# A change to a kernel

A Trainium2 kernel in raw Bass. Each change is traced through the code before it is run; then its result is given, and at the end why.

## The inputs

From the reference program:

~~~python
kernel_name = 'mk_gps_d1_gnn_r16_01db31'
~~~

The reference program's inputs, by name, type and shape:

~~~text
x: float32 [3125, 256]
src: int32 [53125]
dst: int32 [53125]
edge_weight: float32 [53125]
L0_gnn_W: float32 [256, 256]
L0_gnn_b: float32 [256]
L0_mix_Wq: float32 [256, 256]
L0_mix_Wk: float32 [256, 256]
L0_mix_Wv: float32 [256, 256]
L0_mix_Wm: float32 [256, 256]
L0_mix_W1: float32 [512, 512]
L0_mix_W2: float32 [512, 256]
L0_mix_g1: float32 [256]
L0_mix_b1: float32 [256]
L0_mix_g2: float32 [256]
L0_mix_b2: float32 [256]
L0_ffn_gate_w: float32 [256, 16]
L0_ffn_gate_b: float32 [16]
L0_ffn_w1: float32 [16, 256, 512]
L0_ffn_w2: float32 [16, 256, 512]
L0_ffn_w3: float32 [16, 512, 256]
~~~

## The kernel

This version passes the check below. Parts that the changes do not touch are left out, as marked.

~~~python
from contextlib import ExitStack
import concourse.bass as bass
from concourse import mybir
ALU = mybir.AluOpType
ACT = mybir.ActivationFunctionType
F32 = mybir.dt.float32
BF16 = mybir.dt.bfloat16
I32 = mybir.dt.int32
AX = mybir.AxisListType.X
DVE = (mybir.EngineType.DVE,)
PE = (mybir.EngineType.PE,)
SP = (mybir.EngineType.SP,)
P = 128
U = 5
# ... lines 15 to 17 left out
def gps_layer(nc, x, src, dst, edge_weight, gnn_W, gnn_b, Wq, Wk, Wv, Wm, W1, W2, g1, b1, g2, b2,
              gate_w, gate_b, ew1, ew2, ew3, out):
    N, C = x.shape
    KC = C // P
    NT = -(-N // P)
# ... lines 23 to 47 stand in the diff
    EH = ew1.shape[2]
    EHC = EH // P
    ETILES = (2 * N + NE * (P - 1)) // P
# ... lines 51 to 58 stand in the diff
    with ExitStack() as ctx:
        def sb(name, shape, dt=F32):
            return ctx.enter_context(nc.sbuf_tensor(name, shape, dt))
        def sem(name):
            return ctx.enter_context(nc.semaphore(name))
        xnT = sb("xnT", [P, KC, NT * P])
        agg = sb("agg", [P, NT, C])
        arena = sb("arena", [P, 2 * GT * C])
        rows = [arena[:, h * GT * C:(h + 1) * GT * C].rearrange("p (t c) -> p t c", c=C) for h in range(2)]
# ... lines 68 to 81 stand in the diff
        w2 = sb("w2", [P, HC, C])
        gw = sb("gw", [P, KC, NE])
# ... lines 84 to 110 stand in the diff
        in_tile = sb("in_tile", [P, CH, GT])
        record = [sb(f"record{k}", [P, CH, FIELDS, GT]) for k in range(2)]
        in_slot = [sb(f"in_slot{k}", [P, CH, P]) for k in range(2)]
# ... lines 114 to 118 left out
        start_i = sb("start_i", [1, 3, CROSS], I32)
        bin_of = [sb(f"bin_of{h}", [1, GT], I32) for h in range(2)]
        cross_row = [sb(f"cross_row{h}", [1, CROSS], I32) for h in range(2)]
# ... lines 122 to 130 stand in the diff
                at[0] = start
            a = arena[:, at[0]:at[0] + slots_ * width].rearrange("p (s c) -> p s c", c=width)
# ... lines 133 to 154 left out
        e_end = at[0] + (WS - 1) * slot_size
        e_x = e_space[:, slot_size:slot_size + WS * C].rearrange("p (s c) -> p s c", c=C)
        assert e_end + NT * P <= 2 * GT * C
# ... lines 158 to 168 stand in the diff
            n = 1
            for s in shape:
# ... lines 171 to 177 left out
        bank = [psum[:, i * 512:(i + 1) * 512] for i in range(8)]
# ... lines 179 to 181 left out
        edges_padded, edges_loaded, weights_loaded, first_weights, zero_pad = sem("edges_padded"), sem("edges_loaded"), sem("weights_loaded"), sem("first_weights"), sem("zero_pad")
        consts_ready, var_ready, std_ready, xn_ready, y_stored = sem("consts_ready"), sem("var_ready"), sem("std_ready"), sem("xn_ready"), [sem(f"y_stored{h}") for h in range(2)]
        x_loaded = [sem(f"x_loaded{i}") for i in range(TURNS)]
        gnn_turned, gnnT_ready = sem("gnn_turned"), sem("gnnT_ready")
        xn_turned, xnT_kept, ky_made, y_kept, k_exp, k_ready = sem("xn_turned"), sem("xnT_kept"), sem("ky_made"), sem("y_kept"), sem("k_exp"), sem("k_ready")
# ... lines 187 to 194 stand in the diff
        ring_mm, ring_n1, ring_n1T, ring_n1T_sb = sem("ring_mm"), sem("ring_n1"), sem("ring_n1T"), sem("ring_n1T_sb")
        ring_h, ring_h_sb, ring_h2, ring_h2_read = sem("ring_h"), sem("ring_h_sb"), sem("ring_h2"), sem("ring_h2_read")
        ring_x1 = sem("ring_x1")
        ring_n3, n3_stored, ring_n3T, ring_n3T_sb, ring_gate, logits_made = sem("ring_n3"), sem("n3_stored"), sem("ring_n3T"), sem("ring_n3T_sb"), sem("ring_gate"), sem("logits_made")
        ring_var = [sem(f"ring_var{n}") for n in range(3)]
        ring_std = [sem(f"ring_std{n}") for n in range(3)]
        logits_neg, exp_ready, choice_counts, choice_prefix, slots_ready = sem("logits_neg"), sem("exp_ready"), sem("choice_counts"), sem("choice_prefix"), sem("slots_ready")
        etiles_made, row_numbers, tile_numbers = sem("etiles_made"), sem("row_numbers"), sem("tile_numbers")
        places_made, tokens_summed, tokens_ready = sem("places_made"), sem("tokens_summed"), sem("tokens_ready")
        e_weights = [sem(f"e_weights{s}") for s in range(WS)]
        e_rows = [sem(f"e_rows{s}") for s in range(WS)]
        e_turned, e_feat, e_h1, e_h2, e_silu, e_hidden, e_out, e_out_sb = (
            sem("e_turned"), sem("e_feat"), sem("e_h1"), sem("e_h2"), sem("e_silu"), sem("e_hidden"), sem("e_out"), sem("e_out_sb"))
        e_added = sem("e_added")
        x1_stored, gates_made, gates_summed, gates_ready, out_written = sem("x1_stored"), sem("gates_made"), sem("gates_summed"), sem("gates_ready"), sem("out_written")
# ... lines 210 to 212 left out
            return t + 1
        def tile_of(a, i, j):
# ... lines 215 to 232 stand in the diff
            sp.sem_inc(n3_stored, 16)
            def load_x(i):
                if i < TURNS - 1:
                    sp.dma_start(agg[:, i * U:(i + 1) * U, :], x_tiles[:, i * U:(i + 1) * U, :]).then_inc(x_loaded[i], 16)
                else:
                    sp.dma_start(agg[:, NT - U:NT - 1, :], x_tiles[:, NT - U:NT - 1, :]).then_inc(x_loaded[i], 16)
                    sp.wait_ge(zero_pad, 1)
                    sp.dma_start(agg[0:LAST, NT - 1, :], x[(NT - 1) * P:N, :]).then_inc(x_loaded[i], 16)
# ... lines 241 to 248 stand in the diff
            for a, b in ((gnn_raw[:, :, :], gnn_W), (wky[:, :, 0:C], Wk), (wv[:, :, :], Wv)):
                sp.dma_start(a, b.rearrange(chunks, p=P)).then_inc(first_weights, 16)
            for a, b in ((bias_row[:, 0, :], b2), (bias_row[:, 1, :], gnn_b)):
                sp.dma_start(a, b.rearrange("(a c) -> a c", a=1).to_broadcast([P, C])).then_inc(biases_loaded, 16)
# ... lines 253 to 257 left out
            for a, b in loads:
                sp.dma_start(a, b).then_inc(weights_loaded, 16)
            with nc.allow_non_contiguous_dma(reason="two short columns"):
                for k in range(KC):
                    sp.dma_start(g1c[:, k:k + 1], g1[k * P:(k + 1) * P].rearrange("(p a) -> p a", a=1)).then_inc(weights_loaded, 16)
                    sp.dma_start(b1c[:, k:k + 1], b1[k * P:(k + 1) * P].rearrange("(p a) -> p a", a=1)).then_inc(weights_loaded, 16)
            y_tiles = y_rows[0:(NT - 1) * P, :].rearrange("(t p) c -> p t c", p=P)
            for i in range(TURNS):
                sp.wait_ge(y_kept, (i + 1) * U)
# ... lines 267 to 288 left out
            def e_owner(q, s):
                return nc.values_load(owner[0:1, :].rearrange("p (a b) -> p a b", b=WS)[:, bass.ds(q, 1), s], engines=SP,
                                   min_val=0, max_val=NE - 1,
                                   skip_runtime_bounds_check_because="it is a minimum with NE - 1 of a count")
# ... lines 293 to 305 left out
            with sp.Fori(1, ETILES // WS) as q:
                for s in range(WS):
# ... lines 308 to 312 left out
                    sp.wait_ge(e_out, n - WS + 3)
# ... lines 314 to 317 left out
            sp.wait_ge(e_added, 16 * ETILES)
            sp.dma_start(out[0:body, :].rearrange("(p t) c -> p (t c)", p=P),
                         sum_rows[0:body, :].rearrange("(p t) c -> p (t c)", p=P)).then_inc(out_written, 16)
            sp.dma_start(out[body:N, :].rearrange(rest).rearrange("(a b) -> a b", a=16),
                         sum_rows[body:N, :].rearrange(rest).rearrange("(a b) -> a b", a=16)).then_inc(out_written, 16)
            sp.wait_ge(out_written, 32)
        @block.scalar
        def _(act):
            for s in (ring_qexp, ring_msgT_sb, ring_n1T_sb, ring_h_sb, ring_n3T_sb, *ring_std):
                act.sem_inc(s, U)
            act.sem_inc(e_silu, 2)
            act.wait_ge(consts_ready, 1)
            def x_roots(i):
                own = slice(i * U, (i + 1) * U)
# ... lines 332 to 344 stand in the diff
                    act.wait_ge(xn_turned, t + 1)
                    act.activation(xnT[:, :, t * P:(t + 1) * P], bank[j][:, 0:C].rearrange("p (k c) -> p k c", k=KC), ACT.Copy)\
# ... lines 347 to 350 left out
            act.activation(wky[:, :, C:2 * C], bank[6][:, :].rearrange("p (k n) -> p k n", k=KC), ACT.Copy).then_inc(gnnT_ready, 1)
            keep_turned(0)
            x_roots(2)
            slot_hot(0, 0)
# ... lines 355 to 362 stand in the diff
                    act.wait_ge(ky_made, t + 1)
                    if i >= 1:
# ... lines 365 to 368 left out
                    act.activation(y_ring[:, (i % 2) * U + j, :], bank[j][:, C:2 * C], ACT.Copy).then_inc(y_kept, 1)
                    act.drain()
                    act.activation(k_neg[:, j, :], k_neg[:, j, :], ACT.Exp, scale=-1.0).then_inc(k_exp, 1)
                if i + 1 < TURNS:
# ... lines 373 to 385 stand in the diff
                act.activation(neg[:, j, :], neg[:, j, :], ACT.Exp).then_inc(ring_qexp, 1)
            def copy_out(i, j, produced, b, to, done):
                act.wait_ge(produced, ready(i * U + j))
                act.nop(nofuse=True)
                act.activation(to, bank[b][:, 0:C], ACT.Copy).then_inc(done, 1)
# ... lines 391 to 396 left out
            def n1_turned(i, j):
                act.wait_ge(ring_n1T, ready(i * U + j))
                act.nop(nofuse=True)
                for k in range(KC):
                    last = act.activation(feat[:, j, k * P:(k + 1) * P], bank[j][:, k * P:(k + 1) * P], ACT.Identity,
                                          scale=g1c[:, k:k + 1], bias=b1c[:, k:k + 1])
# ... lines 403 to 438 left out
            act.activation(logits[:, :, :], logits[:, :, :], ACT.Exp).then_inc(exp_ready, 1)
            for c in range(2):
                act.wait_ge(etiles_made, c + 1)
                act.activation(numbered[:, c, :, 0, :], in_etile[:, c, :, :], ACT.Copy, scale=token[:, 0, 0:1]).then_inc(row_numbers, 1)
            act.preload_act_table(ACT.Silu)
            with act.Fori(0, ETILES // 2) as i:
                for h in range(2):
                    n = 2 * i + h
                    act.wait_ge(e_h1, n + 3)
                    act.wait_ge(e_hidden, n + 1)
                    act.nop(nofuse=True)
# ... lines 450 to 457 stand in the diff
            pool.memset(epsc[:, :], LN_EPS)
            pool.memset(ones[:, :], 1.0)
            pool.memset(ident[:, :], 0.0)
            pool.memset(before[:, :], 1.0)
            pool.memset(after[:, :], 1.0)
            pool.memset(valid[:, :], 1.0)
# ... lines 464 to 471 stand in the diff
            pool.affine_select(out=before[:, :], in_=before[:, :], compare_op=ALU.is_gt, fill=0.0, base=0,
                               pattern=[[1, P]], channel_multiplier=-1)
            pool.affine_select(out=after[:, :], in_=after[:, :], compare_op=ALU.is_gt, fill=0.0, base=0,
                               pattern=[[-1, P]], channel_multiplier=1)
            pool.affine_select(out=valid[:, NT - 1:NT], in_=valid[:, NT - 1:NT], compare_op=ALU.is_gt, fill=0.0, base=LAST,
                               pattern=[[0, 1]], channel_multiplier=-1)
# ... lines 478 to 484 stand in the diff
            pool.wait_ge(biases_loaded, 32)
            pool.tensor_tensor(bias_row[:, 0, :], bias_row[:, 0, :], bias_row[:, 1, :], ALU.add)
            for i in range(TURNS):
                own = slice(i * U, (i + 1) * U)
                pool.wait_ge(xn_ready, i + 1)
                pool.tensor_tensor(agg[:, own, :], agg[:, own, :], xn[:, own, :], ALU.add)
# ... lines 491 to 509 stand in the diff
                                   token[:, :, 1].unsqueeze(2).to_broadcast([P, NT, ETILES]), ALU.mult).then_inc(tile_numbers, 1)
            def e_gather(n):
                pool.indirect_dma_start(e_x[:, n % WS, :], None, n3_rows, bass.IndirectOffsetOnAxis(ap=token_of[:, n:n + 1], axis=0))\
                    .then_inc(e_rows[n % WS], 16)
            def e_add(n):
# ... lines 515 to 517 left out
                pool.indirect_dma_start(sum_rows, bass.IndirectOffsetOnAxis(ap=back_at[:, n:n + 1], axis=0), e_y[:, n % 2, :], None,
                                        compute_op=ALU.add).then_inc(e_added, 16)
            pool.wait_ge(tokens_ready, 1)
            pool.wait_ge(n3_stored, 16 + 16 * TURNS + 16)
            for n in range(WS):
                e_gather(n)
            pool.wait_ge(x1_stored, 16 * TURNS + 16)
# ... lines 525 to 531 left out
        def _(pe):
            for s in (ring_q, ring_att, ring_msgT, ring_mm, ring_n1T, ring_h, ring_h2, ring_n3T):
                pe.sem_inc(s, U)
            for s in (e_turned, e_h1, e_h2, e_out):
                pe.sem_inc(s, 2)
# ... lines 537 to 543 left out
                                     start=(k == 0), stop=(k == KC - 1))
                return last
# ... lines 546 to 553 stand in the diff
                pe.matmul(ends_col, count_end, ones[:, 0:1], start=True, stop=True).then_inc(prefix_ready, 1)
# ... lines 555 to 560 stand in the diff
                    last = pe.matmul(in_order, in_slot[k % 2][:, c, :], record[k % 2][:, c, :, :].rearrange("p f t -> p (f t)"),
                                     start=(k == 0 and c == 0), stop=(k == CHUNKS - 1 and c == CH - 1))
                last.then_inc(reordered, 1)
# ... lines 564 to 600 left out
            for i in range(TURNS):
# ... lines 602 to 607 left out
                if i + 1 < TURNS:
                    turn_xn(i + 1)
# ... lines 610 to 655 stand in the diff
                pe.nop(nofuse=True)
# ... lines 657 to 795 left out
            for s in range(WS):
# ... lines 797 to 800 left out
                e_down(q * WS + s, s)
        @block.vector
        def _(dve):
# ... lines 804 to 809 stand in the diff
                dve.wait_ge(x_loaded[i], 16 if i < TURNS - 1 else 32)
                for t in range(i * U, (i + 1) * U):
                    dve.bn_stats(x_stat[:, t, 0:6], agg[:, t, :])
# ... lines 813 to 816 left out
            def x_norm(i):
                dve.wait_ge(std_ready, i + 1)
                own = slice(i * U, (i + 1) * U)
# ... lines 820 to 825 left out
            def count_bins(g):
                dve.tensor_tensor(in_bin[:, :, :], edges_of(bin_f, g).unsqueeze(1).to_broadcast([P, BINS, GE]),
                                  iota[:, 0:BINS].unsqueeze(2).to_broadcast([P, BINS, GE]), ALU.is_equal)
                dve.drain()
                flat = in_bin[:, :, :].rearrange("p b c -> p (b c)")
# ... lines 831 to 836 stand in the diff
                dve.tensor_copy(ends[:, :], ends_col)
                dve.drain()
                dve.tensor_tensor(places, places, in_bin[:, :, :], ALU.mult)
                dve.tensor_scalar(meets[:, :], tile_start[:, :], ends[:, 0:1], None, ALU.is_ge)
                dve.drain()
                with nc.allow_low_precision(reason="each sum is one whole number and zeros"):
                    dve.tensor_reduce(place_i[:, 0, :], places.rearrange("p b c -> p c b"), AX, ALU.add)
                dve.drain()
                dve.tensor_scalar(place_i[:, 1, :], place_i[:, 0, :], 7, None, ALU.arith_shift_right)
                dve.tensor_scalar(place_i[:, 2, :], place_i[:, 0, :], P - 1, None, ALU.bitwise_and)
                dve.drain()
                dve.tensor_scalar(place_f[:, :], place_i[:, 2, :], -1.0, None, ALU.mult).then_inc(places_ready, 1)
            def make_records(g, k):
                own = slice(k * CH, (k + 1) * CH)
                dve.drain()
# ... lines 852 to 871 stand in the diff
                dve.scalar_tensor_tensor(node_in_bin[h][:, :], bins_of_tiles, -float(P), node[h][:, 0:GT], ALU.mult, ALU.add)
                dve.tensor_scalar(start_i[:, 1, :], start_i[:, 0, :], 7, None, ALU.arith_shift_right)
                dve.tensor_scalar(start_i[:, 2, :], start_i[:, 0, :], P - 1, None, ALU.bitwise_and)
                dve.drain()
                dve.tensor_scalar(start_i[:, 2, :], start_i[:, 2, :], 0.0, float(GT), ALU.is_equal, ALU.mult)
                dve.tensor_scalar(cross_row[h][:, :], start_i[:, 1, :], float(GT - 1), None, ALU.min)
                dve.drain()
                dve.tensor_tensor(cross_col[h][:, :], start_i[:, 1, :], start_i[:, 2, :], ALU.max)
                dve.drain().then_inc(list_ready, 1)
            def keys(i):
                for j in range(U):
# ... lines 883 to 886 left out
                    dve.scalar_tensor_tensor(keys_of[:, j, :], bank[j][:, 0:C], 0.0, k_neg[:, j, :], ALU.max, ALU.add).then_inc(k_ready, 1)
            x_stats(0)
            dve.wait_ge(edges_loaded, 96)
# ... lines 890 to 903 left out
            make_records(0, 0)
            make_records(0, 1)
# ... lines 906 to 917 stand in the diff
            make_records(1, 0)
            keys(2)
            make_records(1, 1)
# ... lines 921 to 998 stand in the diff
                        dve.wait_ge(ring_q, ready(i * U + j))
                        dve.nop(nofuse=True)
                        dve.tensor_scalar(neg[:, j, :], bank[j][:, 0:C], 0.0, None, ALU.min).then_inc(ring_qneg, 1)
                    if j >= 2:
# ... lines 1003 to 1005 left out
                        dve.scalar_tensor_tensor(wide[:, t, 0:C], bank[t][:, 0:C], 0.0, neg[:, t, :], ALU.max, ALU.add).then_inc(ring_qelu, 1)
# ... lines 1007 to 1096 left out
            pick, first, total = routing(NT), routing(NT), routing(NT)
# ... lines 1098 to 1276 left out
~~~

## The check

Each version is built for the chip and then run in the instruction-level simulator with its race detector on. The run must end, and the outputs must be finite and agree with the reference within bounds. A version can fail by a data race, a semaphore race, a deadlock, NaN or inf, wrong values, a read of memory that it has not written, or a refusal by the build. The simulator fills memory that was never written with NaN and refuses most reads of bytes that still belong to an earlier tile. The race detector takes semaphore waits and drains, with what follows from them, as order. Queue order serves between TensorE's matmuls and transposes, except in the row-tile case below; on another engine it does not order a compute instruction's write after an earlier compute instruction's read, whatever the distance. It also counts as data races, when nothing orders them, two engines on one PSUM bank and 32-partition quadrant, reads included; two matmuls from different row tiles of one tiling mode into one bank and quadrant; and two Pool instructions in which different Q7 cores both read or both write the same 16 partitions, the cores being counted from each operand's start partition. A wait on an engine's compute instruction covers its earlier compute instructions. Most reads of SBUF or PSUM bytes last written under another tensor's name are refused, padding included.

## Change 1, to the kernel above

~~~diff
--- before.py
+++ after.py
@@ -23,25 +23,24 @@
     LAST = N - (NT - 1) * P
     TURNS = NT // U
     E = src.shape[0]
-    NG = 13
-    COLS = -(-E // P)
-    GE = COLS // NG
+    NG = 10
+    GE = -(-E // (P * NG))
+    COLS = GE * NG
+    ALL_COLS = GE * (NG + 2)
+    FULL = E // COLS
+    REST = E - FULL * COLS
     GT = GE
-    LAST_ROW = E - (P - 1) * COLS
     BINS = NT
     CROSS = BINS - 1
-    STEPS = GT + CROSS
     FIELDS = 3
-    CH = 8
+    CH = 7
     CHUNKS = GE // CH
-    GC = 4
-    HOTS = 8
-    LEAD = 4
-    MLOAD = 16
-    PAIRS = CROSS // 2
-    EVICTS = GT + PAIRS
-    RING = 4
-    UNITS = GT // 2 + PAIRS
+    HB = 6
+    ROW_BATCHES = GT // HB
+    BATCHES = (GT + CROSS) // HB
+    UNITS = (GT + CROSS) // 2
+    RING = 6
+    NEVER = -1.0
     HID = W1.shape[1]
     HC = HID // P
     NE = gate_w.shape[1]
@@ -51,8 +50,8 @@
     HD = C // HEADS
     HPC = P // HD
     WS = 4
-    assert NT == U * TURNS and GE * NG == COLS and 0 < LAST_ROW <= COLS and ETILES % WS == 0
-    assert GE % CH == 0 and GT % GC == 0 and GT % MLOAD == 0 and CROSS % 2 == 0 and CROSS <= 32
+    assert NT == U * TURNS and NG % 2 == 0 and FULL < P and ETILES % WS == 0
+    assert GE % CH == 0 and GT % HB == 0 and CROSS % HB == 0 and HB % 2 == 0 and 2 * UNITS % RING == 0
     y_rows = nc.dram_tensor("y_rows", [N, C], F32).ap()
     n3_rows = nc.dram_tensor("n3_rows", [N, C], F32).ap()
     sum_rows = nc.dram_tensor("sum_rows", [N + P, C], F32).ap()
@@ -68,14 +67,14 @@
         xn = arena[:, 0:NT * C].rearrange("p (t c) -> p t c", c=C)
         ident = sb("ident", [P, P])
         iota = sb("iota", [P, P])
-        iota_all = sb("iota_all", [P, NT * P])
         before = sb("before", [P, P])
         after = sb("after", [P, P])
         ones = sb("ones", [P, P])
         valid = sb("valid", [P, NT])
         wq = sb("wq", [P, KC, C])
-        wky = sb("wky", [P, KC, 2 * C])
-        wv = sb("wv", [P, KC, C])
+        early = sb("early", [P, 5 * KC * C])
+        wky = early[:, 0:2 * KC * C].rearrange("p (k c) -> p k c", k=KC)
+        wv, XK, bias_row = (early[:, n * KC * C:(n + 1) * KC * C].rearrange("p (k c) -> p k c", k=KC) for n in (2, 3, 4))
         wm = sb("wm", [P, KC, C])
         gnn_raw = xnT[:, 0, 0:KC * C].rearrange("p (k c) -> p k c", k=KC)
         w1 = sb("w1", [P, 2 * KC, HID])
@@ -84,27 +83,24 @@
         g1c = sb("g1c", [P, KC])
         b1c = sb("b1c", [P, KC])
         g2r = sb("g2r", [P, C])
-        bias_row = sb("bias_row", [P, 2, C])
         gate_row = sb("gate_row", [P, NE])
-        XK = sb("XK", [P, KC, C])
         KV = sb("KV", [P, KC, P + 1])
         KVd = sb("KVd", [P, KC, P + HPC])
         logits = sb("logits", [P, NT, NE])
         slots = sb("slots", [P, 2, NT], I32)
         slot_parts = sb("slot_parts", [P, 2, 2, NT], I32)
         token = sb("token", [P, NT, 2])
-        token_tile = sb("token_tile", [P, ETILES])
-        token_of = sb("token_of", [P, ETILES], I32)
         spare_row = sb("spare_row", [P, 1])
         gates = sb("gates", [P, 2, NT])
         owner = sb("owner", [1, ETILES], I32)
         tiny = sb("tiny", [P, 8, 32])
         epsc = sb("epsc", [P, 1])
-        x_stat = sb("x_stat", [P, NT, 8])
-        x_root = sb("x_root", [P, 2, NT])
+        start_space = logits[:, :, :].rearrange("p t e -> p (t e)")
+        x_stat = start_space[:, 0:8 * NT].rearrange("p (t s) -> p t s", s=8)
+        x_root = start_space[:, 8 * NT:10 * NT].rearrange("p (a t) -> p a t", a=2)
         stat = sb("stat", [P, 3, U, 10])
-        edge_i = sb("edge_i", [P, 2, COLS], I32)
-        edge = sb("edge", [P, FIELDS, COLS])
+        edge_i = sb("edge_i", [P, 2, ALL_COLS], I32)
+        edge = sb("edge", [P, FIELDS, ALL_COLS])
         bin_f = edge_i[:, 1, :].bitcast(F32)
         in_bin = sb("in_bin", [P, BINS, GE])
         count = sb("count", [P, 1 + BINS * GE])
@@ -122,9 +118,12 @@
         cross_col = [sb(f"cross_col{h}", [1, CROSS], I32) for h in range(2)]
         gather_i = [sb(f"gather_i{h}", [P, GT], I32) for h in range(2)]
         node = [sb(f"node{h}", [P, GT + 1]) for h in range(2)]
-        weight = [sb(f"weight{h}", [P, GT + 1]) for h in range(2)]
+        weight = [sb(f"weight{h}", [P, GT]) for h in range(2)]
         node_in_bin = [sb(f"node_in_bin{h}", [P, GT]) for h in range(2)]
-        hot = sb("hot", [P, HOTS, P])
+        cross_bin = sb("cross_bin", [P, CROSS])
+        cross_node = [sb(f"cross_node{h}", [P, CROSS]) for h in range(2)]
+        cross_in_bin = sb("cross_in_bin", [P, CROSS])
+        hot = early[:, 0:3 * HB * P].rearrange("p (b n s) -> p b n s", b=3, n=HB)
         at = [0]
         def ring(width, slots_=U, start=None):
             if start is not None:
@@ -158,11 +157,10 @@
         in_place = arena[:, e_end:e_end + NT * P].bitcast(BF16).rearrange("p (a t s) -> p a t s", a=2, s=P)
         in_etile = e_space[:, 0:NT * ETILES].bitcast(BF16).rearrange("p (a t n) -> p a t n", a=2, n=ETILES)
         numbered = e_space[:, NT * ETILES:3 * NT * ETILES].bitcast(BF16).rearrange("p (a t b n) -> p a t b n", a=2, b=2, n=ETILES)
-        back_at = sb("back_at", [P, ETILES], I32)
-        unused = sb("unused", [P, ETILES])
-        slot_gate = sb("slot_gate", [P, ETILES])
-        gate_rest = sb("gate_rest", [P, 2, NT])
-        gate_piece = sb("gate_piece", [P, 2, 3, NT], BF16)
+        token_tile, unused, slot_gate = (edge[:, 0, n * ETILES:(n + 1) * ETILES] for n in range(3))
+        token_of, back_at = (edge[:, 1, n * ETILES:(n + 1) * ETILES].bitcast(I32) for n in range(2))
+        gate_rest = edge[:, 2, 0:2 * NT].rearrange("p (a t) -> p a t", a=2)
+        gate_piece = edge[:, 2, 2 * NT:5 * NT].bitcast(BF16).rearrange("p (a n t) -> p a n t", a=2, n=3)
         gated = agg[:, :, :].rearrange("p t c -> p (t c)")[:, 0:3 * NT * ETILES].bitcast(BF16).rearrange("p (a t b n) -> p a t b n", a=2, b=3, n=ETILES)
         r_at = [0]
         def routing(*shape, dt=F32):
@@ -187,8 +185,8 @@
         xk_added, xk_ready, kv_made, kvd_ready = sem("xk_added"), sem("xk_ready"), sem("kv_made"), sem("kvd_ready")
         base_ready, biases_loaded = sem("base_ready"), sem("biases_loaded")
         counts_ready, prefix_ready, record_ready, reordered, list_ready = sem("counts_ready"), sem("prefix_ready"), sem("record_ready"), sem("reordered"), sem("list_ready")
-        hot_ready, met, evicted = sem("hot_ready"), sem("met"), sem("evicted")
-        gathered = [[sem(f"gathered{h}_{q}") for q in range(GT // GC)] for h in range(2)]
+        hot_ready, met, evicted, scaled, cross_ready = sem("hot_ready"), sem("met"), sem("evicted"), sem("scaled"), sem("cross_ready")
+        gathered = [[sem(f"gathered{h}_{q}") for q in range(ROW_BATCHES)] for h in range(2)]
         places_ready, slot_hot_ready = sem("places_ready"), sem("slot_hot_ready")
         ring_q, ring_qneg, ring_qexp, ring_qelu = sem("ring_q"), sem("ring_qneg"), sem("ring_qexp"), sem("ring_qelu")
         ring_att, ring_msg, ring_msgT, ring_msgT_sb = sem("ring_att"), sem("ring_msg"), sem("ring_msgT"), sem("ring_msgT_sb")
@@ -215,18 +213,13 @@
             return a[:].rearrange("p (a b) c -> p a b c", b=U)[:, bass.ds(i, 1), j, :].rearrange("p a c -> p (a c)")
         def xnT_of(k, i, j):
             return xnT[:, k, :].rearrange("p (a b c) -> p a b c", b=U, c=P)[:, bass.ds(i, 1), j, :].rearrange("p a c -> p (a c)")
-        def edges_of(a, g, k=None):
-            first = g * GE + (0 if k is None else k * CH)
-            return a[:, first:first + (GE if k is None else CH)]
+        def edges_of(a, g):
+            return a.rearrange("p (g c) -> p g c", c=GE)[:, bass.ds(g, 1), :].rearrange("p g c -> p (g c)")
         count_begin = count[:, 0:BINS * GE].rearrange("p (b c) -> p b c", c=GE)[:, :, 0]
         count_end = count[:, 1:1 + BINS * GE].rearrange("p (b c) -> p b c", c=GE)[:, :, GE - 1]
         x_tiles = x[0:(NT - 1) * P, :].rearrange("(t p) c -> p t c", p=P)
-        def evictions(g, unit):
-            return g * EVICTS + (2 * unit + 2 if unit < GT // 2 else GT + unit - GT // 2 + 1)
-        def evictions_before(g, unit):
-            return evictions(g, unit - RING) if unit >= RING else evictions(g - 1, unit - RING + UNITS)
-        def bank_of(g, unit):
-            return bank[(g * UNITS + unit) % RING]
+        def bank_of(h, unit):
+            return bank[(h * UNITS + unit) % RING]
         block = ctx.enter_context(nc.Block())
         @block.sync
         def _(sp):
@@ -241,8 +234,8 @@
             load_x(0)
             sp.wait_ge(edges_padded, 1)
             for a, b in ((edge_i[:, 0, :], src), (edge_i[:, 1, :], dst), (edge[:, 2, :], edge_weight)):
-                sp.dma_start(a[0:P - 1, :], b[0:(P - 1) * COLS].rearrange("(p c) -> p c", c=COLS)).then_inc(edges_loaded, 16)
-                sp.dma_start(a[P - 1:P, 0:LAST_ROW], b[(P - 1) * COLS:E].rearrange("(p c) -> p c", p=1)).then_inc(edges_loaded, 16)
+                sp.dma_start(a[0:FULL, 0:COLS], b[0:FULL * COLS].rearrange("(p c) -> p c", c=COLS)).then_inc(edges_loaded, 16)
+                sp.dma_start(a[FULL:FULL + 1, 0:REST], b[FULL * COLS:E].rearrange("(p c) -> p c", p=1)).then_inc(edges_loaded, 16)
             for i in range(1, TURNS):
                 load_x(i)
             chunks = "(k p) n -> p k n"
@@ -332,13 +325,31 @@
                 act.wait_ge(var_ready, i + 1)
                 act.activation(x_root[:, 0, own], x_stat[:, own, 7], ACT.Sqrt, bias=epsc[:, 0:1]).then_inc(std_ready, 1)
             def slot_hot(g, k):
-                act.wait_ge(places_ready, g + 1)
-                if g * CHUNKS + k >= 2:
+                if k == 0:
+                    act.wait_ge(places_ready, g + 1)
+                    act.nop(nofuse=True)
+                if k >= 2 or not isinstance(g, int) or g >= 1:
                     act.wait_ge(reordered, g * CHUNKS + k - 1)
+                    act.nop(nofuse=True)
                 for c in range(CH):
                     act.activation(in_slot[k % 2][:, c, :], iota[:, :], ACT.Abs, bias=place_f[:, k * CH + c:k * CH + c + 1])
                 act.drain()
                 act.activation(in_slot[k % 2][:, :, :], in_slot[k % 2][:, :, :], ACT.Relu, scale=-1.0, bias=1.0).then_inc(slot_hot_ready, 1)
+            def scale_rows(times, h, q):
+                act.wait_ge(gathered[h][q], 16 * HB * times)
+                act.nop(nofuse=True)
+                for t in range(q * HB, (q + 1) * HB):
+                    last = act.activation(rows[h][:, t, :], rows[h][:, t, :], ACT.Copy, scale=weight[h][:, t:t + 1])
+                last.then_inc(scaled, 1)
+            def cross_nodes(g, h):
+                act.wait_ge(list_ready, g + 1)
+                act.nop(nofuse=True)
+                _, col_of = nc.values_load_multi_w_load_instructions(
+                    cross_col[h][0:1, :], engines=(mybir.EngineType.Activation,), min_val=0, max_val=GT,
+                    skip_runtime_bounds_check_because="tiles are clipped when the list is made")
+                for b in range(CROSS):
+                    last = act.activation(cross_node[h][:, b:b + 1], node[h][:, bass.ds(col_of[b], 1)], ACT.Copy)
+                last.then_inc(cross_ready, 1)
             def keep_turned(i):
                 for j in range(U):
                     t = i * U + j
@@ -355,8 +366,10 @@
             slot_hot(0, 1)
             x_roots(3)
             slot_hot(0, 2)
+            slot_hot(0, 3)
             x_roots(4)
-            slot_hot(0, 3)
+            slot_hot(0, 4)
+            slot_hot(0, 5)
             for i in range(TURNS):
                 for j in range(U):
                     t = i * U + j
@@ -373,13 +386,36 @@
                     keep_turned(i + 1)
                 if i >= 1:
                     slot_hot(1, i - 1)
+            slot_hot(1, 4)
+            slot_hot(1, 5)
             act.wait_ge(xk_added, NT)
             act.activation(XK[:, :, :], bank[5][:, :].rearrange("p (k c) -> p k c", k=KC), ACT.Copy).then_inc(xk_ready, 1)
-            for g in range(2, NG):
-                for k in range(CHUNKS):
-                    slot_hot(g, k)
+            cross_nodes(0, 0)
+            for q in range(ROW_BATCHES):
+                scale_rows(1, 0, q)
+            def ahead(g, times, h):
+                scale_rows(times, h, 0)
+                cross_nodes(g + 1, h)
+                scale_rows(times, h, 1)
+                scale_rows(times, h, 2)
+                slot_hot(g + 2, 0)
+                scale_rows(times, h, 3)
+                slot_hot(g + 2, 1)
+                scale_rows(times, h, 4)
+                slot_hot(g + 2, 2)
+                scale_rows(times, h, 5)
+                slot_hot(g + 2, 3)
+                scale_rows(times, h, 6)
+                slot_hot(g + 2, 4)
+                slot_hot(g + 2, 5)
+            with act.Fori(0, NG // 2 - 1) as i:
+                ahead(2 * i, i + 1, 1)
+                ahead(2 * i + 1, i + 2, 0)
+            ahead(NG - 2, NG // 2, 1)
+            for k in range(CHUNKS):
+                slot_hot(NG + 1, k)
             act.wait_ge(weights_loaded, 16 * 11)
-            act.wait_ge(evicted, NG * EVICTS)
+            act.wait_ge(evicted, RING + NG * UNITS)
             def q_exp(i, j):
                 act.wait_ge(ring_qneg, ready(i * U + j))
                 act.nop(nofuse=True)
@@ -450,8 +486,8 @@
                     act.activation(e_act[:, h, :], bank[h][:, :], ACT.Silu).then_inc(e_silu, 1)
         @block.gpsimd
         def _(pool):
-            pool.memset(edge_i[96:P, :, LAST_ROW:COLS], 0)
-            pool.memset(edge[96:P, 2, LAST_ROW:COLS], 0.0)
+            pool.memset(edge_i[:, :, :], 0)
+            pool.memset(edge[:, 2, :], 0.0)
             pool.drain().then_inc(edges_padded, 1)
             pool.memset(agg[:, NT - 1, :], 0.0)
             pool.drain().then_inc(zero_pad, 1)
@@ -464,8 +500,7 @@
             pool.memset(KVd[:, :, :], 0.0)
             pool.memset(count[:, 0:1], 0.0)
             for h in range(2):
-                pool.memset(node[h][:, GT:GT + 1], 0.0)
-                pool.memset(weight[h][:, GT:GT + 1], 0.0)
+                pool.memset(node[h][:, GT:GT + 1], NEVER)
             pool.drain()
             pool.affine_select(out=ident[:, :], in_=ident[:, :], compare_op=ALU.not_equal, fill=1.0, base=0,
                                pattern=[[-1, P]], channel_multiplier=1)
@@ -478,7 +513,7 @@
             pool.iota(iota[:, :], [[1, P]], base=0, channel_multiplier=0, allow_small_or_imprecise_dtypes=True)
             pool.iota(tile_start[:, :], [[P, GT]], base=0, channel_multiplier=0, allow_small_or_imprecise_dtypes=True)
             pool.drain().then_inc(consts_ready, 1)
-            pool.iota(iota_all[:, :], [[1, NT * P]], base=0, channel_multiplier=0, allow_small_or_imprecise_dtypes=True)
+            pool.iota(cross_bin[:, :], [[P, CROSS]], base=P, channel_multiplier=0, allow_small_or_imprecise_dtypes=True)
             pool.iota(token[:, :, 0], [[0, NT]], base=0, channel_multiplier=1, allow_small_or_imprecise_dtypes=True)
             pool.iota(token[:, :, 1], [[1, NT]], base=1, channel_multiplier=0, allow_small_or_imprecise_dtypes=True)
             pool.iota(spare_row[:, :], [[0, 1]], base=N + P, channel_multiplier=1, allow_small_or_imprecise_dtypes=True)
@@ -491,19 +526,20 @@
                 pool.drain()
                 pool.tensor_tensor(agg[:, own, :], agg[:, own, :], bias_row[:, 0, :].unsqueeze(1).to_broadcast([P, U, C]), ALU.add)
             pool.drain().then_inc(base_ready, 1)
-            def gather(g):
-                h = g % 2
+            def gather(g, h):
                 pool.wait_ge(list_ready, g + 1)
-                if g >= 2:
-                    pool.wait_ge(met, (g - 1) * STEPS)
+                pool.nop(nofuse=True)
                 for t in range(GT):
                     pool.indirect_dma_start(rows[h][:, t, :], None, y_rows,
-                                            bass.IndirectOffsetOnAxis(ap=gather_i[h][:, t:t + 1], axis=0)).then_inc(gathered[h][t // GC], 16)
+                                            bass.IndirectOffsetOnAxis(ap=gather_i[h][:, t:t + 1], axis=0)).then_inc(gathered[h][t // HB], 16)
             pool.wait_ge(xk_added, NT)
             pool.wait_ge(y_stored[0], 64)
             pool.wait_ge(y_stored[1], 32)
-            for g in range(NG):
-                gather(g)
+            gather(0, 0)
+            gather(1, 1)
+            with pool.Fori(0, NG // 2 - 1) as i:
+                for h in range(2):
+                    gather(2 * i + h + 2, h)
             for c in range(2):
                 pool.wait_ge(etiles_made, c + 1)
                 pool.tensor_tensor(numbered[:, c, :, 1, :], in_etile[:, c, :, :],
@@ -546,8 +582,10 @@
             pe.wait_ge(consts_ready, 1)
             def prefix(g):
                 pe.wait_ge(counts_ready, g + 1)
-                if g >= 1:
+                pe.nop(nofuse=True)
+                if not isinstance(g, int) or g >= 1:
                     pe.wait_ge(list_ready, g)
+                    pe.nop(nofuse=True)
                 pe.matmul(cross_before, before[:, :], count_end, start=True, stop=False)
                 pe.matmul(cross_before, after[:, :], count_begin, start=False, stop=True)
                 pe.matmul(ends_row, ones[:, 0:1], count_end, start=True, stop=True)
@@ -555,6 +593,7 @@
             def reorder(g, k):
                 pe.wait_ge(record_ready, g * CHUNKS + k + 1)
                 pe.wait_ge(slot_hot_ready, g * CHUNKS + k + 1)
+                pe.nop(nofuse=True)
                 if k == 0:
                     pe.matmul(bins_of_tiles, ones[0:BINS, :], meets[:, :], start=True, stop=True)
                 for c in range(CH):
@@ -610,46 +649,43 @@
                 sum_xk(i)
                 if i >= 1:
                     reorder(1, i - 1)
+            reorder(1, 4)
+            reorder(1, 5)
             pe.wait_ge(xk_ready, 1)
             for m in range(KC):
                 for k in range(KC):
                     last = pe.matmul(bank[6][:, (m + 1) * P:(m + 2) * P], XK[:, k, m * P:(m + 1) * P], wv[:, k, m * P:(m + 1) * P],
                                      start=(k == 0), stop=(k == KC - 1))
             last.then_inc(kv_made, 1)
-            def add_up(g):
-                h = g % 2
-                pe.wait_ge(list_ready, g + 1)
-                for t in range(GT):
-                    n = g * STEPS + t
-                    if t % GC == 0:
-                        pe.wait_ge(gathered[h][t // GC], 16 * GC * (g // 2 + 1))
-                    pe.wait_ge(hot_ready, n + 1)
-                    if t % 2 == 0 and g * UNITS + t // 2 >= RING:
-                        pe.wait_ge(evicted, evictions_before(g, t // 2))
-                    pe.matmul(bank_of(g, t // 2)[:, (t % 2) * C:(t % 2 + 1) * C], hot[:, n % HOTS, :], rows[h][:, t, :],
-                              start=True, stop=True).then_inc(met, 1)
-                    if g + 2 < NG and t == 12:
+            def add_up(g, h):
+                for b in range(BATCHES):
+                    if b == ROW_BATCHES:
+                        _, row_of = nc.values_load_multi_w_load_instructions(
+                            cross_row[h][0:1, :], engines=PE, min_val=0, max_val=GT - 1,
+                            skip_runtime_bounds_check_because="tiles are clipped when the list is made")
+                    pe.wait_ge(hot_ready, g * BATCHES + b + 1)
+                    if b < ROW_BATCHES:
+                        pe.wait_ge(scaled, g * ROW_BATCHES + b + 1)
+                    for n in range(HB):
+                        step = b * HB + n
+                        if n % 2 == 0:
+                            pe.wait_ge(evicted, g * UNITS + step // 2 + 1)
+                            pe.nop(nofuse=True)
+                        of_tile = (rows[h][:, step, :] if step < GT else
+                                   rows[h][:, bass.ds(row_of[step - GT], 1), :].rearrange("p t c -> p (t c)"))
+                        last = pe.matmul(bank_of(h, step // 2)[:, (n % 2) * C:(n % 2 + 1) * C], hot[:, (h * BATCHES + b) % 3, n, :], of_tile,
+                                         start=True, stop=True)
+                        if n % 2 == 1:
+                            last.then_inc(met, 1)
+                    if b == 2:
                         prefix(g + 2)
-                    if g + 2 < NG and t == 28:
-                        reorder(g + 2, 0)
-                _, row_of = nc.values_load_multi_w_load_instructions(
-                    cross_row[h][0:1, :], engines=PE, min_val=0, max_val=GT - 1,
-                    skip_runtime_bounds_check_because="tiles are clipped when the list is made")
-                for b in range(CROSS):
-                    n = g * STEPS + GT + b
-                    unit = GT // 2 + b // 2
-                    pe.wait_ge(hot_ready, n + 1)
-                    if b % 2 == 0:
-                        pe.wait_ge(evicted, evictions_before(g, unit))
-                    pe.matmul(bank_of(g, unit)[:, (b % 2) * C:(b % 2 + 1) * C], hot[:, n % HOTS, :],
-                              rows[h][:, bass.ds(row_of[b], 1), :].rearrange("p t c -> p (t c)"),
-                              start=True, stop=True).then_inc(met, 1)
-                    if g + 2 < NG and b in (2, 10, 18):
-                        reorder(g + 2, (b + 6) // 8)
-            for g in range(NG):
-                add_up(g)
+                    if b >= 5:
+                        reorder(g + 2, b - 5)
+            with pe.Fori(0, NG // 2) as i:
+                for h in range(2):
+                    add_up(2 * i + h, h)
             pe.wait_ge(weights_loaded, 16 * 11)
-            pe.wait_ge(evicted, NG * EVICTS)
+            pe.wait_ge(evicted, RING + NG * UNITS)
             pe.wait_ge(kvd_ready, 1)
             def query(i, j):
                 pe.wait_ge(ring_h2_read, free(i * U + j))
@@ -804,6 +840,7 @@
             for s in (ring_qneg, ring_qelu, ring_msg, ring_n1, ring_h2_read, ring_x1, ring_n3, *ring_var):
                 dve.sem_inc(s, U)
             dve.sem_inc(logits_made, 1)
+            dve.sem_inc(evicted, RING)
             for s in (e_feat, e_hidden, e_out_sb):
                 dve.sem_inc(s, 2)
             def x_stats(i):
@@ -831,6 +868,7 @@
                 dve.tensor_tensor_scan(count[:, 1:1 + BINS * GE], flat, flat, 0.0, ALU.add, ALU.max).then_inc(counts_ready, 1)
             def find_places(g):
                 dve.wait_ge(prefix_ready, g + 1)
+                dve.nop(nofuse=True)
                 places = count[:, 1:1 + BINS * GE].rearrange("p (b c) -> p b c", c=GE)
                 dve.scalar_tensor_tensor(places, cross_before.unsqueeze(2).to_broadcast([P, BINS, GE]), -1.0, places,
                                          ALU.add, ALU.add)
@@ -852,20 +890,20 @@
                 dve.tensor_tensor(in_tile[:, :, :], place_i[:, 1, own].unsqueeze(2).to_broadcast([P, CH, GT]),
                                   iota[:, 0:GT].unsqueeze(1).to_broadcast([P, CH, GT]), ALU.is_equal)
                 dve.drain()
-                if g * CHUNKS + k >= 2:
+                if k >= 2 or not isinstance(g, int) or g >= 1:
                     dve.wait_ge(reordered, g * CHUNKS + k - 1)
-                for f in range(FIELDS):
-                    last = dve.tensor_tensor(record[k % 2][:, :, f, :], in_tile[:, :, :],
-                                             edges_of(edge[:, f, :], g, k).unsqueeze(2).to_broadcast([P, CH, GT]), ALU.mult)
-                last.then_inc(record_ready, 1)
-            def make_list(g):
-                h = g % 2
+                    dve.nop(nofuse=True)
+                fields = edge[:, :, :].rearrange("p f (g c) -> p f g c", c=GE)[:, :, bass.ds(g, 1), own].rearrange("p f g c -> p (g c) f")
+                dve.tensor_tensor(record[k % 2][:, :, :, :], in_tile[:, :, :].unsqueeze(2).to_broadcast([P, CH, FIELDS, GT]),
+                                  fields.unsqueeze(3).to_broadcast([P, CH, FIELDS, GT]), ALU.mult).then_inc(record_ready, 1)
+            def make_list(g, h):
                 field = [in_order[:, f * GT:(f + 1) * GT] for f in range(FIELDS)]
                 dve.wait_ge(reordered, (g + 1) * CHUNKS)
+                dve.nop(nofuse=True)
                 dve.drain()
                 dve.tensor_copy(gather_i[h][:, :], field[1])
                 dve.tensor_copy(node[h][:, 0:GT], field[0])
-                dve.tensor_copy(weight[h][:, 0:GT], field[2])
+                dve.tensor_copy(weight[h][:, :], field[2])
                 dve.tensor_copy(bin_of[h][:, :], bins_of_tiles[0:1, :])
                 dve.tensor_copy(start_i[:, 0, :], ends_row[:, 0:CROSS])
                 dve.drain()
@@ -906,12 +944,14 @@
             x_stats(3)
             x_norm(2)
             make_records(0, 2)
+            make_records(0, 3)
             x_stats(4)
             x_norm(3)
-            make_records(0, 3)
+            make_records(0, 4)
+            make_records(0, 5)
             x_norm(4)
             keys(0)
-            make_list(0)
+            make_list(0, 0)
             count_bins(1)
             keys(1)
             find_places(1)
@@ -921,78 +961,73 @@
             make_records(1, 2)
             keys(3)
             make_records(1, 3)
+            make_records(1, 4)
             keys(4)
-            make_list(1)
-            def hot_row(g, t):
-                n = g * STEPS + t
-                dve.tensor_scalar(hot[:, n % HOTS, :], iota[:, :], node_in_bin[g % 2][:, t:t + 1], weight[g % 2][:, t:t + 1],
-                                  ALU.is_equal, ALU.mult).then_inc(hot_ready, 1)
-            def hot_cross(g, b, col):
-                n = g * STEPS + GT + b
-                dve.tensor_scalar(hot[:, n % HOTS, :], iota_all[:, (b + 1) * P:(b + 2) * P], node[g % 2][:, bass.ds(col, 1)],
-                                  weight[g % 2][:, bass.ds(col, 1)], ALU.is_equal, ALU.mult).then_inc(hot_ready, 1)
-            def evict_row(g, t, its_bin):
-                own = agg[:, bass.ds(its_bin, 1), :].rearrange("p t c -> p (t c)")
-                dve.wait_ge(met, g * STEPS + (t | 1) + 1)
-                dve.wait_ge(evicted, g * EVICTS + t)
-                dve.tensor_tensor(own, bank_of(g, t // 2)[:, (t % 2) * C:(t % 2 + 1) * C], own, ALU.add).then_inc(evicted, 1)
-            def evict_pair(g, a):
-                own = agg[:, 2 * a + 1:2 * a + 3, :].rearrange("p t c -> p (t c)")
-                dve.wait_ge(met, g * STEPS + GT + 2 * a + 2)
-                dve.wait_ge(evicted, g * EVICTS + GT + a)
-                dve.tensor_tensor(own, bank_of(g, GT // 2 + a), own, ALU.add).then_inc(evicted, 1)
-            def add_up(g):
-                h = g % 2
-                if g == 0:
-                    for t in range(LEAD):
-                        hot_row(g, t)
-                for t in range(GT):
-                    if t % MLOAD == 0:
-                        _, its_bin = nc.values_load_multi_w_load_instructions(
-                            bin_of[h][0:1, t:t + MLOAD], engines=DVE, min_val=0, max_val=BINS - 1,
+            make_records(1, 5)
+            make_list(1, 1)
+            def hot_batch(h, b):
+                into = hot[:, (h * BATCHES + b) % 3, :, :]
+                if b < ROW_BATCHES:
+                    nodes = node_in_bin[h][:, b * HB:(b + 1) * HB]
+                else:
+                    nodes = cross_in_bin[:, (b - ROW_BATCHES) * HB:(b - ROW_BATCHES + 1) * HB]
+                dve.tensor_tensor(into, iota[:, :].unsqueeze(1).to_broadcast([P, HB, P]), nodes.unsqueeze(2).to_broadcast([P, HB, P]),
+                                  ALU.is_equal).then_inc(hot_ready, 1)
+            def add_up(g, h):
+                for b in range(BATCHES):
+                    if b in (0, 4):
+                        first_tile = b * HB
+                        _, bin_at = nc.values_load_multi_w_load_instructions(
+                            bin_of[h][0:1, first_tile:min(first_tile + 4 * HB, GT)], engines=DVE, min_val=0, max_val=BINS - 1,
                             skip_runtime_bounds_check_because="a tile's first edge lies in a bin")
-                    if t == GT - LEAD:
-                        _, col_of = nc.values_load_multi_w_load_instructions(
-                            cross_col[h][0:1, :], engines=DVE, min_val=0, max_val=GT,
-                            skip_runtime_bounds_check_because="tiles are clipped when the list is made")
-                    if t + LEAD < GT:
-                        hot_row(g, t + LEAD)
+                    if b + 2 == ROW_BATCHES:
+                        dve.wait_ge(cross_ready, g + 1)
+                        dve.nop(nofuse=True)
+                        dve.tensor_tensor(cross_in_bin[:, :], cross_node[h][:, :], cross_bin[:, :], ALU.subtract)
+                        dve.drain()
+                    if b + 2 < BATCHES:
+                        hot_batch(h, b + 2)
                     else:
-                        hot_cross(g, t + LEAD - GT, col_of[t + LEAD - GT])
-                    evict_row(g, t, its_bin[t % MLOAD])
-                    if g + 2 < NG:
-                        if t == 2:
-                            count_bins(g + 2)
-                        if t == 16:
-                            find_places(g + 2)
-                        if t in (22, 26):
-                            make_records(g + 2, (t - 22) // 4)
-                for b in range(CROSS):
-                    if b + LEAD < CROSS:
-                        hot_cross(g, b + LEAD, col_of[b + LEAD])
-                    elif g + 1 < NG:
-                        hot_row(g + 1, b + LEAD - CROSS)
-                    if b % 2 == 1:
-                        evict_pair(g, b // 2)
-                    if g + 2 < NG and b in (3, 11):
-                        make_records(g + 2, 2 + b // 8)
-                if g + 2 < NG:
-                    make_list(g + 2)
+                        hot_batch(1 - h, b + 2 - BATCHES)
+                    for unit in range(b * HB // 2, (b + 1) * HB // 2):
+                        dve.wait_ge(met, g * UNITS + unit + 1)
+                        dve.nop(nofuse=True)
+                        if unit < GT // 2:
+                            for n in range(2):
+                                own = agg[:, bass.ds(bin_at[2 * unit + n - first_tile], 1), :].rearrange("p t c -> p (t c)")
+                                last = dve.tensor_tensor(own, bank_of(h, unit)[:, n * C:(n + 1) * C], own, ALU.add)
+                                if n == 0:
+                                    dve.drain()
+                        else:
+                            first = 2 * unit - GT + 1
+                            own = agg[:, first:first + 2, :].rearrange("p t c -> p (t c)")
+                            last = dve.tensor_tensor(own, bank_of(h, unit), own, ALU.add)
+                        last.then_inc(evicted, 1)
+                        dve.drain()
+                    if b == 0:
+                        count_bins(g + 2)
+                    if b == 3:
+                        find_places(g + 2)
+                    if 4 <= b < 4 + CHUNKS:
+                        make_records(g + 2, b - 4)
+                make_list(g + 2, h)
             dve.wait_ge(base_ready, 1)
-            for g in range(NG):
-                add_up(g)
-                if g == 0:
-                    dve.wait_ge(kv_made, 1)
-                    for m in range(KC):
-                        dve.tensor_scalar(KV[:, m, 0:P], bank[6][:, (m + 1) * P:(m + 2) * P], 1.0 / N, None, ALU.mult)
-                        dve.tensor_copy(KV[:, m, P:P + 1], bank[6][:, m:m + 1])
-                    dve.drain()
-                    for a in range(HPC):
-                        own = slice(a * HD, (a + 1) * HD)
-                        dve.tensor_copy(KVd[own, :, a * HD:(a + 1) * HD], KV[own, :, a * HD:(a + 1) * HD])
-                        dve.tensor_copy(KVd[own, :, P + a:P + a + 1], KV[own, :, P:P + 1])
-                    dve.drain().then_inc(kvd_ready, 1)
-            dve.drain()
+            dve.wait_ge(kv_made, 1)
+            dve.drain()
+            hot_batch(0, 0)
+            hot_batch(0, 1)
+            with dve.Fori(0, NG // 2) as i:
+                for h in range(2):
+                    add_up(2 * i + h, h)
+            for m in range(KC):
+                dve.tensor_scalar(KV[:, m, 0:P], bank[6][:, (m + 1) * P:(m + 2) * P], 1.0 / N, None, ALU.mult)
+                dve.tensor_copy(KV[:, m, P:P + 1], bank[6][:, m:m + 1])
+            dve.drain()
+            for a in range(HPC):
+                own = slice(a * HD, (a + 1) * HD)
+                dve.tensor_copy(KVd[own, :, a * HD:(a + 1) * HD], KV[own, :, a * HD:(a + 1) * HD])
+                dve.tensor_copy(KVd[own, :, P + a:P + a + 1], KV[own, :, P:P + 1])
+            dve.drain().then_inc(kvd_ready, 1)
             def queries(i):
                 for j in range(U + 2):
                     if j < U:
~~~

### Trace

1. The diff, hunk by hunk:
 - Constants: `NG` 13→10, `GE` recomputed, `CH` 8→7, `HB = 6`, `RING` 4→6; `UNITS` redefined; new `BATCHES` and padded `ALL_COLS`.
 - Buffers: `early` holds `wky`, `wv`, `XK`, `bias_row`, and later `hot` with three slots. `x_stat` and `x_root` lie in `logits`; expert scratch lies in `edge`. `cross_bin`, `cross_node` and `cross_in_bin` are new, `iota_all` goes.
 - Semaphores: `scaled` and `cross_ready` are new; `gathered` has one entry per batch; `evicted` starts at `RING`.
 - Edge loads: `FULL` rows and `REST`, over full zero memsets.
 - ScalarE: `scale_rows`, `cross_nodes`, `ahead` in a loop.
 - GpSimd: `gather` loses its `met` wait and is looped; `NEVER` goes into `node`.
 - TensorE: `add_up` works in batches, with `prefix` and `reorder` of `g + 2` always.
 - VectorE: the record multiplies of `make_records` as one instruction, `hot_batch`, batched `add_up`, `KV` moved after the loop.

2. Sizes. `x_roots(4)` is the last root call, so TURNS = 5, NT = 25 and CROSS = 24. The preamble calls `make_records(0, 0)` to `(0, 5)`, so CHUNKS = 6 and GE = 42. The old GE was a multiple of 16; at 32 it gave 416 columns, so E is just under 53248 and E/1280 rounds up to 42, which agrees. ROW_BATCHES = 7, BATCHES = 66/6 = 11, UNITS = 33. All the printed asserts on these hold: 42 % 7, 42 % 6, 24 % 6 and 66 % 6 are 0.

3. Padding groups. `add_up(9)` prepares group 11, whose columns end at 12·42 = 504 = `ALL_COLS`. Pool zeroes all of `edge_i` and field 2 of `edge` before the loads, gated by `edges_padded`. Field 0's conversion is in left-out lines. The slices stay in bounds.

4. Can `gather` overwrite `rows[h]` early, with the `met` wait removed? `gather(2, 0)` waits `list_ready` ≥ 3. That increment ends `make_list(2, 0)`, after VectorE's `add_up(0)` waited `met` up to 33, which covers every matmul on `rows[0]`. The same chain covers `weight`, `gather_i` and ScalarE's scaling through `scaled`. Closed by `dve.wait_ge(met, g * UNITS + unit + 1)`.

5. `gathered` and `scaled` counts. Each `gathered[h][q]` gets 6 DMAs of 16, or 96 a group. `scale_rows` waits 96·times: group 0 uses times 1, `ahead(0, 1, 1)` serves group 1 with times 1, `ahead(1, 2, 0)` group 2 with times 2, and the final call group 9 with times 5. Full increments are awaited, as the Trainium skill's DMA page demands. `scaled` rises 7 a group, matching `g * ROW_BATCHES + b + 1`.

6. PSUM ring. Unit u of group 0 waits `evicted` ≥ u+1; the initial 6 admit units 0–5, and unit 6 needs the first eviction. Odd groups start at bank 33 % 6 = 3; after 66 units the ring is back at 0. Banks 0–5 are disjoint from bank 6, where the `KV` sums wait. Bank 5's copy to `XK` is ordered by `xk_ready`. The bank ring's wrap is sound; `hot` has its own modulus to check.

7. Deadlock? VectorE's b = 5 needs `cross_ready` ≥ g+1, made by `cross_nodes(0, 0)` or the previous `ahead`. `find_places(g + 2)` at b = 3 needs TensorE's `prefix` at b = 2, which needs `count_bins` at b = 0. `reorder` chunk 0 at TensorE b = 5 needs `make_records` chunk 0 at VectorE b = 4. `make_records` chunk 5 at b = 9 waits for chunk 3, reordered at TensorE b = 8. ScalarE's `slot_hot` has no later dependency. No cycle shows.

8. Reuse of `early` by `hot`. With C = 256, `early` is 2560 columns and `hot` takes 2304. The first `hot_batch` follows `base_ready` (Pool's `bias_row` reads) and `kv_made` (TensorE's reads of `XK`, `wv` and earlier `wky`), then a drain. The aliases share one tensor name. This reuse closes.

9. Do the three `hot` slots wrap correctly? Both sides index `(h * BATCHES + b) % 3`. Over a pair of groups the index runs 0 to 21, then returns to 0. Since 22 % 3 = 1, the slot sequence at the wrap is index 20 → slot 2, 21 → slot 0, 0 → slot 0. Two successive batches share slot 0.

10. First trip, even group g = 0. At b = 0, `hot_batch(0, 2)` fills slot 2. At b = 8 index 10 goes to slot 1. At b = 9, `hot_batch(1, 0)` takes 11 % 3 = 2, last used by batch 8, whose `met` was awaited at b = 8. This transition is safe.

11. Odd group g = 1. At b = 8, `hot_batch(1, 10)` writes slot 21 % 3 = 0, then VectorE waits `met` for batch 8's units. At b = 9, `b + 2 < BATCHES` is 11 < 11, false, so `hot_batch(0, 0)` writes slot 0. TensorE reads slot 0 as batch 10's stationary operand, `hot[:, (1 * 11 + 10) % 3, n, :]`.

12. Is there a line ordering that write after those reads? At that point VectorE has waited `met` only to 33 + 27 = 60, the end of batch 8. Batch 10 is units 30–32, `met` 64–66, awaited at b = 10. TensorE waits `hot_ready` ≥ 22, satisfied by the b = 8 write, and nothing makes it wait for or precede the next one. `evicted` holds batch 10 only until batch 8 is evicted. VectorE's drain says nothing of TensorE reads. So write and read of slot 0 are unordered, on every odd group from g = 1. Should the write come first, batch 10 would multiply by group 2's first pattern, giving wrong cross-bin sums.

13. Remaining places. The combined record multiply has three free dimensions per operand, legal by shape. `node` rewrites follow `cross_ready`, and `cross_node` rewrites follow `list_ready`. `cross_row` loads on TensorE follow `list_ready` through `scaled`. Clipped column GT reads -1, which matches no bin. The arena grows by 20480 bytes against removals such as `iota_all` at 12800; the total cannot be formed from printed lines. NE, which must give at least 10 columns of `logits` per tile, is 16 by the shape of `L0_ffn_gate_w`.

14. Weighing. Steps 4 to 8 close. The wrap of `hot` in steps 9 to 12 is certain on every schedule, because no semaphore links the two accesses, and it arises in the loop's first trip. The forecast is a data race on `hot` slot 0 between VectorE's `hot_batch(0, 0)` and TensorE's batch 10 of an odd group. Wrong values would be its consequence; a build refusal over space is the lesser risk.

Verdict before the run: it fails with a data race (chance of passing: 4 in 100).

### Result

The version failed with a data race.

~~~text
RaceCondition: Single-core race (core 0)
READ(early) without proper synchronization with prior op WRITE(early) which is DVE instruction #355, but this READ is only synchronized with DVE instructions through #354.
Prior Instruction I-7687 : DVE TensorTensor out=[dt.float32@early_set:[[2560, 128], [1, 768]]] in=[dt.float32@iota_set:[[128, 128], [0, 6], [1, 128]], dt.float32@node_in_bin0_set:[[42, 128], [1, 6], [0, 128]]] op=AluOpType.is_equal  update:S[hot_ready]++1
Current Instruction I-4840 :  PE Matmult out=[dt.float32@psum_set+1536:[[4096, 128], [1, 256]]] in=[dt.float32@arena_set:R[PE_tmp_4838][[21504, 128], [1, 256]], dt.float32@early_set:[[2560, 128], [1, 128]]] start_tensor_calc=True stop_tensor_calc=True tile_size=(128, 128) tile_position=(0, 0) 
~~~

## Trying a fix

Step 12 found this fault. I-7687 is `hot_batch(0, 0)`, reading `node_in_bin0` into `early` columns 0 to 767; I-4840, writing bank 3 (`psum_set+1536`), is batch 10's unit 30. Two slots divide 22, provided each refill follows `met` for the batch it replaces.

~~~diff
--- before.py
+++ after.py
@@ -124,5 +124,5 @@
         cross_node = [sb(f"cross_node{h}", [P, CROSS]) for h in range(2)]
         cross_in_bin = sb("cross_in_bin", [P, CROSS])
-        hot = early[:, 0:3 * HB * P].rearrange("p (b n s) -> p b n s", b=3, n=HB)
+        hot = early[:, 0:2 * HB * P].rearrange("p (b n s) -> p b n s", b=2, n=HB)
         at = [0]
         def ring(width, slots_=U, start=None):
@@ -674,5 +674,5 @@
                         of_tile = (rows[h][:, step, :] if step < GT else
                                    rows[h][:, bass.ds(row_of[step - GT], 1), :].rearrange("p t c -> p (t c)"))
-                        last = pe.matmul(bank_of(h, step // 2)[:, (n % 2) * C:(n % 2 + 1) * C], hot[:, (h * BATCHES + b) % 3, n, :], of_tile,
+                        last = pe.matmul(bank_of(h, step // 2)[:, (n % 2) * C:(n % 2 + 1) * C], hot[:, (h * BATCHES + b) % 2, n, :], of_tile,
                                          start=True, stop=True)
                         if n % 2 == 1:
@@ -967,5 +967,5 @@
             make_list(1, 1)
             def hot_batch(h, b):
-                into = hot[:, (h * BATCHES + b) % 3, :, :]
+                into = hot[:, (h * BATCHES + b) % 2, :, :]
                 if b < ROW_BATCHES:
                     nodes = node_in_bin[h][:, b * HB:(b + 1) * HB]
@@ -986,8 +986,4 @@
                         dve.tensor_tensor(cross_in_bin[:, :], cross_node[h][:, :], cross_bin[:, :], ALU.subtract)
                         dve.drain()
-                    if b + 2 < BATCHES:
-                        hot_batch(h, b + 2)
-                    else:
-                        hot_batch(1 - h, b + 2 - BATCHES)
                     for unit in range(b * HB // 2, (b + 1) * HB // 2):
                         dve.wait_ge(met, g * UNITS + unit + 1)
@@ -1005,4 +1001,8 @@
                         last.then_inc(evicted, 1)
                         dve.drain()
+                    if b + 2 < BATCHES:
+                        hot_batch(h, b + 2)
+                    else:
+                        hot_batch(1 - h, b + 2 - BATCHES)
                     if b == 0:
                         count_bins(g + 2)
~~~

Each refill now follows `met` for all three units of the batch that last read its slot, also across 21 to 0. `hot_ready` counts keep their order, and TensorE's next batch already has its pattern, so no cycle appears: batch b needs only the refill after batch b - 2. `hot` shrinks to 1536 columns, so space does not grow. A second fault in the looped code or left-out lines, hidden by this one, is the main risk. Chance of passing: 77 in 100.

The patched version passed the check.

The pass bears out the two slots together with the later refill, and shows no second fault in this check; no run tested the move or the slot count alone, and the patched version was not run on a chip. It cures the fault: the write follows the reads by `met`. It gives up the third pattern and the chance to write batch b + 2's pattern while batch b is still being multiplied.

## Why change 1 failed

The rule is the check's: a write and a read on two engines need a chain with a semaphore wait in it, here from the last matmul on a slot to its refill. Before the change, `n % HOTS` ran on across groups, and the slot refilled for step t + `LEAD` held step t - 4, whose `met` was already awaited. The Trainium skill's architecture page says engines synchronize only through semaphores, so a chip could also multiply by the next group's pattern (not run).

The trace in hindsight. Steps 9 to 12 decided it. Step 12 names `evicted` as what holds TensorE; the chain through `record_ready` at its b = 9 also reaches VectorE's b = 8, and still falls short of the write. The message's row length of 42 for `node_in_bin0` confirms the GE inferred in step 2. The patched version keeps the change's sizes and buffers apart from `hot`, which settles step 13's doubt about space for this build. Field 0's conversion in step 3 rests on left-out lines.

To carry over. When a rotating buffer is indexed inside a loop body whose index restarts, name for each refill, the one at the restart included, the batch that last read the slot, and check that a wait the writer has passed covers that batch's reads. A slot count that does not divide the batches per trip brings that batch closer for some refills at the restart; with reader and writer on two engines, this is safe only if the wait still covers it.
